# A change to a kernel

A Trainium2 kernel in raw Bass. Each change is traced through the code before it is run; then its result is given, and at the end why.

## The inputs

The reference program's inputs, by name, type and shape:

~~~text
x: float32 [625, 768]
src: int32 [10000]
dst: int32 [10000]
edge_type_4: int32 [10000]
L0_gnn_W1: float32 [4, 768, 768]
L0_gnn_root1: float32 [768, 768]
L0_gnn_b1: float32 [768]
L0_gnn_W2: float32 [4, 768, 768]
L0_gnn_root2: float32 [768, 768]
L0_gnn_b2: float32 [768]
L0_gnn_W3: float32 [4, 768, 768]
L0_gnn_root3: float32 [768, 768]
L0_gnn_b3: float32 [768]
L1_gnn_W1: float32 [768, 768]
L1_gnn_b1: float32 [768]
L1_gnn_W2: float32 [768, 768]
L1_gnn_b2: float32 [768]
L2_gnn_W1: float32 [768, 1024]
L2_gnn_a_src1: float32 [4, 256]
L2_gnn_a_dst1: float32 [4, 256]
L2_gnn_b1: float32 [1024]
L2_gnn_g1: float32 [1024]
L2_gnn_be1: float32 [1024]
L2_gnn_Wr1: float32 [768, 1024]
L2_gnn_br1: float32 [1024]
L2_gnn_W2: float32 [1024, 768]
L2_gnn_a_src2: float32 [1, 768]
L2_gnn_a_dst2: float32 [1, 768]
L2_gnn_b2: float32 [768]
L2_gnn_g2: float32 [768]
L2_gnn_be2: float32 [768]
L2_gnn_Wr2: float32 [1024, 768]
L2_gnn_br2: float32 [768]
L3_gnn_W1: float32 [768, 768]
L3_gnn_a_src1: float32 [8, 96]
L3_gnn_a_dst1: float32 [8, 96]
L3_gnn_b1: float32 [768]
L3_gnn_W2: float32 [768, 768]
L3_gnn_a_src2: float32 [1, 768]
L3_gnn_a_dst2: float32 [1, 768]
L3_gnn_b2: float32 [768]
~~~

## The kernel

This version passes the check below. Parts that the changes do not touch are left out, as marked.

~~~python
from contextlib import ExitStack
import concourse.bass as bass
from concourse import mybir
F32 = mybir.dt.float32
F32R = mybir.dt.float32r
BF16 = mybir.dt.bfloat16
FP16 = mybir.dt.float16
I32 = mybir.dt.int32
I16 = mybir.dt.int16
ALU = mybir.AluOpType
ACT = mybir.ActivationFunctionType
AX = mybir.AxisListType
N = 625
D = 768
E = 10000
BP = 125
NB = N // BP
KC = D // 128
# ... lines 19 to 34 left out
HID = 1024
HEADS2, C2 = 4, 256
HEADS3, C3 = 8, 96
# ... lines 38 to 45 left out
PIECES = [(0, 384), (384, 384)]
K8 = HID // 128
# ... lines 48 to 56 left out
WPITCH = HW + 2 * HEADS3
BASE_L1 = RLAYERS * L0_CHUNKS
BASE_L2 = BASE_L1 + 2 * gemm_chunks(KC, PIECES)
BASE_L2B = BASE_L2 + 2 * gemm_chunks(KC, PIECES1)
BASE_L3 = BASE_L2B + 2 * gemm_chunks(K8, PIECES)
NCHUNKS = BASE_L3 + 2 * gemm_chunks(KC, PIECES)
# ... lines 63 to 65 left out
class Attention:
    def __init__(self, before, heads, c, k, pieces, residual, chunk, loops, events, kept):
# ... lines 68 to 84 left out
        self.head0 = g.head0 + g.heads if g else 0
# ... lines 86 to 88 left out
        if residual:
            first = list(range(NB)) if g is None else [2, 0, 1, 3, 4]
# ... lines 91 to 107 left out
        self.out_banks = 2 if self.by_head else 3 if residual else 4
        self.p_ring, self.g_ring = 4, 2
        self.source0 = (0 if g.index == 0 else g.source0 + len(g.tiles)) if g else 0
    def free_count(self, i):
        last = [j for j in range(i) if self.banks[j] == self.banks[i]]
        return self.gemm0 + last[-1] + 1 if last else 0
    def parts_of_tile(self, j):
        return self.part0 + max(i for i, p in enumerate(self.parts) if p[1] == j) + 1
    def parts_of_turn(self, v):
        return self.part0 + max(i for i, p in enumerate(self.parts) if p[0] == v) + 1
    def blocks_of_turn(self, v):
        return self.tile0 * NB + min(4 * (v + 1), len(self.tiles) * NB)
    def turns_within(self, tiles):
        return self.turns if tiles == len(self.tiles) else tiles * NB // 4
    def pair_bank(self, h):
        return 5 if self.residual else 4 if self.by_head else 2
# ... lines 124 to 134 stand in the diff
A_ROWS = (("L2_gnn_a_src1", "L2_gnn_a_dst1"), ("L2_gnn_a_src2", "L2_gnn_a_dst2"),
          ("L3_gnn_a_src1", "L3_gnn_a_dst1"), ("L3_gnn_a_src2", "L3_gnn_a_dst2"))
PRE_RING = 4
def score_chunks():
    return [(i, p, k) for i, q in enumerate(LAYERS) for p in range(len(q.pieces)) for k in range(q.k)]
def score_slots():
    halves = [(1, 0, i) for i in range(H_UNITS)] + [(1, 1, i) for i in range(2 * NB, H_UNITS)]
    halves += [(2, 0, i) for i in range(1, H_UNITS)]
    chunks, table = list(range(len(PRE))), {}
    for at in halves:
        if chunks:
            n = 2 if PRE[chunks[0]][0] in (1, 3) else 1
            table[at], chunks = chunks[:n], chunks[n:]
    assert not chunks
    return table
PRE = score_chunks()
PRE_SLOTS = score_slots()
class Memory:
    def __init__(self, nc):
# ... lines 154 to 164 left out
        ah = xn + D * NB * 4
# ... lines 166 to 177 left out
        self.xn = at("x_nat", [128, NB, D], F32, xn)
# ... lines 179 to 185 left out
        self.bias0 = at("rgcn_bias", [128, RLAYERS, D], F32, bias)
# ... lines 187 to 238 left out
        self.before = at("strictly_before", [128, BP], BF16, tail + 3072)
# ... lines 240 to 256 left out
        self.xres = at("x_residual", [128, NB, D], F32, ah)
# ... lines 258 to 264 left out
        self.bias1 = at("gcn_bias", [128, 2, D], F32, bias)
        self.counts_f = at("counts_wide", [128, 2, N], F32, bias)
        self.al_neg2 = at("al_src_slope_negative", [128, NB, HEADS3], F32, bias + 5056)
# ... lines 268 to 278 left out
        self.par = [at("par0", [128, HID], F32, h), at("par1", [128, HID], F32, tail),
                    None, at("par3", [128, HID], F32, x + 40000)]
        self.dest0 = [at("dest_even", [128, HID], F32, ah + 56416 + 25024), self.par[3]]
        self.par0b = at("par0b", [128, D], F32, h + 3072)
        self.xh8 = at("x8T_hi", [128, K8, N], F32R, x)
        self.xl8 = at("x8T_lo", [128, K8, N], F32R, x + 20000)
        cols = small + 512
        self.al = at("al", [128, NB, 2 * HEADS3], F32, ah + 99008)
        (self.al_src2, self.al_max) = (at(n, [128, NB, HEADS3], F32, ah + 99008 + 320 + 160 * i) for i, n in enumerate(
            ("al_src_slope", "al_max")))
        self.row12 = at("row_steep_flat", [128, 2, NB, HEADS3], F32, bias + 8832)
        self.al_parts = at("al_parts", [128, NB * 2 * HEADS3], F32R, bias + 8832)
        self.row_sel = at("row_select", [128, HEADS3], F32R, bias + 9152)
        self.al_sum = at("al_sum", [128, NB, HEADS3], F32, ah + 99008 + 640)
        self.row1, self.row2 = self.row12[:, 0, :, :], self.row12[:, 1, :, :]
        self.al_steep = at("al_src_steep", [128, NB, HEADS3], F32, ah + 56416 + 23840)
# ... lines 295 to 304 left out
        self.pre_part = at("score_parts", [128, K8, 2], F32, ah + 15360 + 9216)
# ... lines 306 to 309 left out
def program(nc, x, src, dst, etype, weights, rgcn_bias, gcn_bias, vec, out):
    ctx = ExitStack()
    with ctx:
        nc.disable_value_cache = True
        mem = Memory(nc)
        ps = ctx.enter_context(nc.psum_tensor("psum", [128, 8 * 512], F32))
        def sem(name):
            return ctx.enter_context(nc.semaphore(name))
# ... lines 318 to 370 left out
        xT_lo_ready = sem("xT_lo_ready")
# ... lines 372 to 384 left out
        res_biased = sem("res_biased")
# ... lines 386 to 393 left out
        UNITS = 2 * NB
        T_L1 = UNITS * (1 + RLAYERS)
# ... lines 396 to 443 left out
                for t in range(GROUP):
                    out.append(("tile", s, t))
                    if (s, t) in WEIGHTS_AFTER:
                        out.append(("weights",) + WEIGHTS_AFTER[s, t])
                    if (s, t) in COPY_AFTER:
                        out.append(("copy",) + COPY_AFTER[s, t])
                    if t in ROOTS_AFTER[s]:
                        out.append(("root",) + roots.pop(0))
                    if s and t >= 14 and t % 5 == 4 and (t - 14) // 5 < NB:
                        out.append(("odd", s - 1, (t - 14) // 5))
                out.append(("sweep", s))
                if s < SWEEPS - 1:
                    out.append(("root",) + roots.pop(0))
            return out
        plan = adjacency_plan()
        block = ctx.enter_context(nc.Block())
        gemm_done = sem("gemm_done")
        gemm_read = sem("gemm_read")
        params_loaded = sem("params_loaded")
        b2_loaded = sem("b2_loaded")
        pre_loaded = [sem(f"pre_loaded{i}") for i in range(PRE_RING)]
        pre_rows_loaded = [sem(f"pre_rows_loaded{i}") for i in range(2)]
        pre_used = sem("pre_used")
        pre_sums = sem("pre_sums")
        sums_moved = sem("sums_moved")
        wa_ready = sem("wa_ready")
        al_split = sem("al_split")
        al_copied = sem("al_copied")
        al_turned = sem("al_turned")
        al_ready = sem("al_ready")
        row_sent = sem("row_sent")
        row_kept = sem("row_kept")
        max_done = sem("max_done")
        cols_ready = sem("cols_ready")
        flat_sent = sem("flat_sent")
        flat_kept = sem("flat_kept")
        pair_sent = sem("pair_sent")
        tile_scored = sem("tile_scored")
        tile_exp = sem("tile_exp")
        tile_ready = sem("tile_ready")
# ... lines 484 to 506 left out
        T_Q = [T_L1 + (1 + i) * UNITS for i in range(4)]
# ... lines 508 to 526 left out
        def made_by_vector(q, h, k):
            return scored(q, h, k) - LATE * (h if q is Q2 else HEADS3 if q is Q3 else 0)
        def made_late(h, k):
            return LATE * h + k - (NB - LATE) + 1
# ... lines 531 to 539 left out
        def turned_part(q, v, first, last):
            return bank(q.turn_banks[v % len(q.turn_banks)], (first - 4 * v) * BP, (last - 4 * v) * BP)
        def blocks(t):
            return t.rearrange("p (c n) -> p c n", c=NB)
        def head_out(h):
            return ps[0:BP, h % 2 * 512:h % 2 * 512 + NB * Q2.w].rearrange("p (m w) -> p m w", m=NB)
        def bias_strip(h):
            return mem.par[1][0:BP, h * C3:(h + 1) * C3].rearrange("p (a c) -> p a c", a=1).to_broadcast([BP, NB, C3])
        def strip(h):
            return mem.resid[0:BP, :, h * C3:(h + 1) * C3]
        def unit_bank(q, u):
            a, width = q.units[u]
            return bank(q.out_bank(u), 0, width)
        def dest0(b):
            return mem.dest0[b % 2][0:BP, :]
        X8_BANKS = [4, 3] * 3 + [5, 6, 7, 4]
        EXPS_AHEAD = [(), range(NB), (), range(2)]
# ... lines 557 to 563 stand in the diff
            return mem.br1[0][0:BP, a:a + width] if a < HW else mem.br1[1][0:BP, a - HW:a - HW + width]
        def feat(q, m, h0=0, h1=None):
            v = mem.feat[0:BP, 0:NB * q.heads * q.w].rearrange("p (m h w) -> p m h w", m=NB, h=q.heads)
            return v[:, m, h0:q.heads if h1 is None else h1, 0:q.c]
        def feat_flat(q, m, a, e):
            v = mem.feat[0:BP, 0:NB * q.heads * q.w].rearrange("p (m n) -> p m n", m=NB)
            return v[:, m, a:e]
        def features_of(q, piece):
            a, width = piece
            h, out = a // q.c, []
            while h * q.c < a + width:
                p, e = max(a, h * q.c), min(a + width, (h + 1) * q.c)
                out.append((h, p - h * q.c, e - h * q.c, p - a))
                h += 1
            return out
        def masks_at(layer, n):
# ... lines 580 to 593 left out
        def _(sp):
            for i, v in enumerate((src, dst, etype)):
                sp.dma_start(mem.edges_i[0:BP, i, :], v.rearrange("(p t) -> p t", t=ET)).then_inc(edges_loaded, 16)
            sp.dma_start(mem.xn[0:BP, :, :], x.rearrange("(m p) d -> p m d", p=BP)).then_inc(x_loaded, 16)
            sp.dma_start(mem.bias0[0:BP, :, :].rearrange("p l d -> p (l d)"),
                         rgcn_bias.rearrange("(a l) d -> a (l d)", a=1).to_broadcast([BP, RLAYERS * D])
# ... lines 600 to 611 left out
            for m in range(NB):
                sp.dma_start(mem.xres[0:BP, m, :], x.rearrange("(m p) d -> p m d", p=BP)[:, m, :]).then_inc(res_loaded, 16)
# ... lines 614 to 619 left out
            sp.dma_start(mem.bias1[0:BP, :, :].rearrange("p l d -> p (l d)"),
                         gcn_bias.rearrange("(a l) d -> a (l d)", a=1).to_broadcast([BP, 2 * D])
# ... lines 622 to 628 left out
            for m in range(NB - 1):
                sp.wait_ge(normed[5], m + 1)
                sp.dma_start(o[:, m, :], mem.xres[0:BP, m, :]).then_inc(stored, 16)
            sp.wait_ge(half_normed, 1)
            sp.dma_start(o[:, NB - 1, HW:D], mem.xres[0:BP, NB - 1, HW:D]).then_inc(stored, 16)
            sp.wait_ge(stored, 16 * (NB + 1))
        @block.gpsimd
        def _(pool):
# ... lines 637 to 742 left out
            def q0_gain(b):
                pool.wait_ge(normed[2], b + 1)
                nc.gpsimd.tensor_tensor(dest0(b), dest0(b), mem.par[1][0:BP, :], ALU.mult).then_inc(gained, 1)
# ... lines 746 to 753 left out
            pool.wait_ge(params_loaded, 16 * 3)
# ... lines 755 to 769 left out
            def skip_row(m):
                x = mem.xres[0:BP, m, :]
                nc.gpsimd.tensor_tensor(x, x, mem.par[3][0:BP, 0:D], ALU.add).then_inc(rows_added, 1)
            def q1_residual(m):
                r = mem.resid[0:BP, m, 0:D]
                pool.wait_ge(gemm_read, Q1.gemm0 + NB * (len(Q1.pieces) + 1) + m + 1)
                nc.gpsimd.tensor_tensor(r, r, mem.xres[0:BP, m, :], ALU.add).then_inc(bias_added, 1)
            def q1_gain(b):
                pool.wait_ge(normed[3], b + 1)
                nc.gpsimd.tensor_tensor(mem.xres[0:BP, b, :], mem.xres[0:BP, b, :], mem.par[0][0:BP, 0:D], ALU.mult
                                        ).then_inc(gained, 1)
            split_to(Q1.chunk + 24)
            pool.wait_ge(params_loaded, 16 * 7)
            nc.gpsimd.tensor_tensor(mem.par[3][0:BP, 0:D], mem.par[3][0:BP, 0:D], mem.par0b[0:BP, :], ALU.add
                                    ).then_inc(rows_added, 1)
            pool.wait_ge(rows_added, 1)
            for m in range(NB):
                skip_row(m)
            split_to(Q1.end)
            pool.wait_ge(rows_added, 1 + NB)
            for b in range(NB):
                if b == NB - 1:
                    split_to(Q1.end + 3)
                q1_residual(b)
                if b:
                    q1_gain(b - 1)
            split_to(Q1.end + 7)
            q1_gain(NB - 1)
            split_to(Q2.end + 8)
            pool.wait_ge(params_loaded, 16 * 8)
            pool.wait_ge(tile_ready, made_by_vector(Q1, 0, NB - 1))
            late_counts = [mem.counts_f[0:BP, 0, :], mem.counts_f[0:BP, 1, :], mem.par0b[0:BP, 0:N]]
# ... lines 802 to 809 stand in the diff
                    nc.gpsimd.tensor_tensor(t, t, counts, ALU.mult).then_inc(late_ready, 1)
            def unit_bias(h):
                pool.wait_ge(part_read, Q2.unit0 + h + 1)
                nc.gpsimd.tensor_tensor(strip(h), strip(h), bias_strip(h), ALU.add).then_inc(elu_in, 1)
            def unit_sum(h):
                e, t = mem.elu[0:BP, h % 2, :, :], strip(h)
                pool.wait_ge(elu_out, h + 1)
                nc.gpsimd.tensor_scalar(e, e, 1.0, -1.0, ALU.min, ALU.add).then_inc(elu_low, 1)
# ... lines 818 to 836 stand in the diff
                for i in range(2):
                    act.wait_ge(turned, u0 + (2 * m + i + 1))
                    u = unit(k, m, i)
                    nc.scalar.activation(unit_out(dst_hi, u), unit_in(turn_bank(2 * m + i, banks), u), func
                                         ).then_inc(xT_hi_ready, 1)
            act.wait_ge(consts_ready, 1)
            for r in range(NREL):
                ins = nc.scalar.activation(mem.cnt[:, r, NB - 1, :], mem.iota[:, :], ACT.Copy, scale=0.0)
            ins.then_inc(counts_cleared, 1)
            def read_bank(m):
                nc.scalar.activation(mem.packed[0:BP, m, 0:512], bank(m), ACT.Copy).then_inc(sweep_read, 1)
            def read_tails(s):
                act.wait_ge(sweep_done, s + 1)
                act.wait_ge(decoded, s * PER_SWEEP)
                nc.scalar.activation(mem.packed[0:BP, 0:4, 512:NC],
                                     bank(5).rearrange("p (m n) -> p m n", m=4)[:, :, 0:TAIL], ACT.Copy
# ... lines 853 to 885 left out
            def sources(tiles):
                act.wait_ge(negatives_ready, 1)
                at = MADE_BY_ACT.index(tiles[0])
                for i, (s, t) in enumerate(tiles):
# ... lines 890 to 894 left out
                for i, (s, t) in enumerate(tiles):
# ... lines 896 to 961 left out
            pre_order = list(PRE_SLOTS)
            def load_chunk(c):
# ... lines 964 to 966 left out
                if k == 0:
                    if n >= 2:
                        ends = [x for x, o in enumerate(PRE) if o[2] == LAYERS[o[0]].k - 1]
# ... lines 970 to 983 left out
            for m in range(NB):
                turn_hi(UNITS, KC, mem.xh, ACT.Relu, m, FIRST_BANKS)
            for l in range(1, RLAYERS):
# ... lines 987 to 997 left out
                if l < RLAYERS - 1:
                    for m in range(NB):
                        turn_hi(l * UNITS + UNITS, KC, mem.xh, ACT.Relu, m, WIDE_BANKS)
# ... lines 1001 to 1016 left out
            def x_res(m):
                return mem.xres[0:BP, m, :]
            in_steps((std(0), 0), (norm(0, x_nat, x_res), 1), (hi(T_L1 - UNITS, KC, mem.xh, banks=WIDE_BANKS), 2))
# ... lines 1020 to 1028 left out
            for layer in range(2):
                for n in range(2 * NB):
                    gcn_hi(layer, n)
                if layer == 0:
                    for p in range(UNITS):
                        turn_hi_g(p)
            def load_row(name, row, width):
                act.dma_start(row[0:BP, 0:width],
                              vec[name].rearrange("(a n) -> a n", a=1).to_broadcast([BP, width])
                              ).then_inc(params_loaded, 16)
# ... lines 1039 to 1050 left out
            def keep_flat(q, h):
                if apart(q, h):
                    act.wait_ge(flat_sent, h)
                else:
                    act.wait_ge(pair_sent, q.head0 + h - HEADS2 + 1)
# ... lines 1056 to 1060 left out
            def source_below(h, k):
                t = source_tile(Q2, h, k)
                act.wait_ge(tile_scored, scored(Q2, h, k))
                nc.scalar.activation(t, t, ACT.Relu, bias=mem.al_neg2[0:BP, k, h:h + 1], scale=-1.0).then_inc(below_zero, 1)
            def source_exp_below(h, k):
                t = source_tile(Q2, h, k)
                act.wait_ge(below_zero, made_late(h, k))
                nc.scalar.activation(t, t, ACT.Exp, scale=-1.0).then_inc(tile_exp, 1)
# ... lines 1069 to 1079 left out
            def feature_product(q, loads={}):
                n = len(q.pieces)
                for g, bank_ in enumerate(q.banks[0:NB * n]):
                    piece, m = g // NB, g % NB
                    if m == 0 and piece:
                        split_hi(q.chunk + (piece + 1) * q.k + 8)
                    elif g == NB - 1:
                        split_hi(q.chunk + WRING)
                    act.wait_ge(gemm_done, q.gemm0 + g + 1)
                    if g < NB:
                        ins = nc.scalar.activation(mem.al[0:BP, m, 0:2 * q.heads], bank(bank_, HW, HW + 2 * q.heads), ACT.Copy)
                        if g == NB - 1:
                            ins.then_inc(al_ready, 1)
                    a, width = q.pieces[piece % n]
                    b = bank(bank_, 0, width)
                    if a % q.c == 0 and width % q.c == 0:
                        ins = nc.scalar.activation(feat(q, m, a // q.c, (a + width) // q.c),
                                                   b.rearrange("p (h c) -> p h c", c=q.c), ACT.Copy)
                    else:
                        for h, p, e, off in features_of(q, (a, width)):
                            ins = nc.scalar.activation(feat_flat(q, m, h * q.w + p, h * q.w + e),
                                                       b[:, off:off + e - p], ACT.Copy)
                    ins.then_inc(gemm_read, 1)
                    if g == NB - 1:
                        act.wait_ge(al_turned, q.index + 1)
                        w, a = 2 * q.heads, row_col(q)
                        nc.scalar.activation(mem.al_T[0:w, 0:4 * BP], ps[0:w, a:a + 4 * BP], ACT.Copy)
                        nc.scalar.activation(mem.al_T[0:w, 4 * BP:N], ps[0:w, a + 512:a + 512 + BP], ACT.Copy).then_inc(al_copied, 1)
                        if q.index:
                            split_hi(q.chunk + q.k + 10)
                            if not q.by_head:
                                keep_flat(q, 0)
                            for k in EXPS_AHEAD[q.index]:
                                source_exp(q, 0, k)
                        else:
                            split_hi(q.chunk + q.k + 8)
                    elif piece == 1 and q is Q2 and m == 2:
                        keep_flat(q, 0)
                    elif piece == 1 and q is Q3 and m < NB - len(EXPS_AHEAD[3]):
                        source_exp(q, 0, len(EXPS_AHEAD[3]) + m)
                    if g in loads:
                        load_row(*loads[g])
                    if m == NB - 1:
                        for step, h in q.kept_after.get(piece, ()):
                            split_hi(q.chunk + q.k + step + 7)
                            keep_row(h)
# ... lines 1126 to 1149 left out
            par = mem.par
            act.wait_ge(out_done, OUT_L1 + NB)
            act.wait_ge(sums_moved, 1)
            for args in (("L2_gnn_b1", par[0], HID), ("L2_gnn_g1", par[1], HID)):
                load_row(*args)
            in_steps((std(1), 0), (hi(T_Q[0], KC, mem.xh), 1), (norm(1, x_nat, x_res), 0))
            split_hi(Q0.chunk + KC + 4)
            act.wait_ge(counts_kept, 1)
            def load_part(name, row, a, width, done):
                act.dma_start(row[0:BP, 0:width],
                              vec[name][a:a + width].rearrange("(a n) -> a n", a=1).to_broadcast([BP, width])
                              ).then_inc(done, 16)
            load_part("L2_gnn_br1", mem.br1[0], 0, HW, params_loaded)
            feature_product(Q0)
            split_hi(Q0.chunk + 26)
            act.wait_ge(max_done, HEADS2 * NB)
            load_part("L2_gnn_br1", mem.br1[1], HW, HID - HW, br1_loaded)
# ... lines 1167 to 1173 left out
            load_row("L2_gnn_be1", par[0], HID)
# ... lines 1175 to 1179 left out
            for j in range(4 * NB + 7):
# ... lines 1181 to 1191 left out
                if j - 1 in X8_AT:
                    turn_hi_unit(T_Q[1], K8, mem.xh8, X8_AT[j - 1], X8_BANKS)
# ... lines 1194 to 1196 left out
            load_part("L2_gnn_b2", par[1], 0, D, b2_loaded)
            split_hi(Q0.end + AHEAD)
            feature_product(Q1, {NB - 1: ("L2_gnn_br2", par[3], D), NB + 1: ("L2_gnn_be2", mem.par0b, D),
                                 NB + 3: ("L2_gnn_g2", par[0], D)})
            def q1_read(b, half):
# ... lines 1202 to 1204 left out
                out_scaled(Q1, 2 * b + half, mem.xres[0:BP, b, a:a + HW])
            split_hi(Q1.chunk + 25)
            for i in range(NB + 1):
                residual_read(Q1, i)
            for s in range(NB + 2):
                if s + 1 < NB:
                    residual_read(Q1, NB + s + 1)
                if s == NB - 1:
                    split_hi(Q1.end + 7)
                if s < NB:
                    q1_read(s, 0)
                elif s == NB:
                    split_hi(Q1.end + AHEAD)
                if 0 <= s - 2 < NB:
                    turn_hi(T_Q[2], KC, mem.xh, ACT.Copy, s - 2)
                if 0 <= s - 1 < NB:
                    std(4)(s - 1)
                    norm(4, x_res, x_res)(s - 1)
                if s < NB:
                    q1_read(s, 1)
                    std(3)(s)
# ... lines 1226 to 1232 stand in the diff
                else:
                    act.wait_ge(last_biased, 1)
                if h >= 2:
                    act.wait_ge(layer_ready, NB + h - 1)
                nc.scalar.activation(mem.elu[0:BP, h % 2, :, :], strip(h), ACT.Exp).then_inc(elu_out, 1)
                if h < LAST:
                    nc.scalar.activation(strip(h), strip(h), ACT.Relu).then_inc(elu_pos, 1)
            def turn_hi_x3(n):
                m, i = X3_UNITS[n]
                u = unit(KC, m, i)
                act.wait_ge(turned, T_Q[3] + n + 1)
                nc.scalar.activation(unit_out(mem.xh, u), unit_in(X3_BANKS[n], u), ACT.Copy).then_inc(xT_hi_ready, 1)
            def head_read(h):
                act.wait_ge(z_ready, len(Q0.units) + NB + h + 1)
                for m in range(NB):
                    ins = nc.scalar.activation(strip(h)[:, m, :], head_out(h)[:, m, 0:C3], ACT.Copy,
                                               scale=mem.z[0:BP, m, h % 2:h % 2 + 1])
                ins.then_inc(part_read, 1)
            def head_exps(h):
# ... lines 1252 to 1258 stand in the diff
            head_exps(0)
            for h in range(HEADS3):
                if h == LAST:
                    for n in range(NB):
                        turn_hi_x3(n)
                if h:
                    head_read(h - 1)
                if h + 1 < HEADS3:
                    keep_flat(Q2, h + 1)
                    head_exps(h + 1)
                if h:
                    elu_exp(h - 1)
                split_hi(min(chunks_split[0] + 3, Q2.end + AHEAD))
# ... lines 1272 to 1278 stand in the diff
                norm(5, x_nat, x_res)(s)
            std(5)(NB - 1)
            norm(5, lambda m: x_nat(m)[:, 0:HW], lambda m: x_res(m)[:, 0:HW])(NB - 1)
            act.wait_ge(normed[5], NB)
            act.dma_start(out.rearrange("(m p) d -> p m d", p=BP)[:, NB - 1, 0:HW], mem.xres[0:BP, NB - 1, 0:HW]
                          ).then_inc(stored, 16)
        @block.vector
        def _(dve):
            steps = [0]
            def link(ins):
                steps[0] += 1
                ins.then_inc(vchain, 1)
                dve.wait_ge(vchain, steps[0])
            def turn_lo(u0, k, dst_hi, dst_lo, relu, m, banks=RING_BANKS):
                for i in range(2):
                    dve.wait_ge(xT_hi_ready, u0 + (2 * m + i + 1))
# ... lines 1295 to 1301 left out
                    ins.then_inc(xT_lo_ready, 1)
            dve.wait_ge(edges_loaded, 48)
            for i, t in enumerate((mem.src_f, mem.dst_f, mem.typ_f)):
# ... lines 1305 to 1343 left out
            def fill(b):
# ... lines 1345 to 1355 left out
                for k, data in enumerate((mem.key_h, mem.code_h)):
# ... lines 1357 to 1509 left out
            def x_nat(m, a=0, e=D):
                return mem.xn[0:BP, m, a:e]
            def x_res(m, a=0, e=D):
                return mem.xres[0:BP, m, a:e]
# ... lines 1514 to 1575 left out
            def weight_sum(raw, row, out):
# ... lines 1577 to 1580 left out
                return nc.vector.tensor_tensor_reduce(
                    out=mem.pre_out[:, n % 2, 0:raw.shape[-1]], in0=raw, in1=row, scale=1.0, scalar=0.0,
# ... lines 1583 to 1701 left out
            for m in range(NB):
                lo(UNITS, relu=True, banks=FIRST_BANKS)(m)
            dve.wait_ge(xT_lo_ready, 2 * UNITS)
            extra_columns()
            for l in range(1, RLAYERS):
# ... lines 1707 to 1712 left out
                if l < RLAYERS - 1:
                    in_steps((lambda m: root_sum(l, 1, m), 0),
                             (lo(l * UNITS + UNITS, relu=True, banks=WIDE_BANKS), 1))
                    dve.wait_ge(xT_lo_ready, (l + 2) * UNITS)
# ... lines 1717 to 1722 left out
            in_steps((rgcn_out, 0), (shift(0), 1), (lo(T_L1 - UNITS, banks=WIDE_BANKS), 2))
            dve.wait_ge(xT_lo_ready, T_L1)
# ... lines 1725 to 1728 left out
            def masks(n):
# ... lines 1730 to 1734 left out
                row = bank(7, 0, e - a)
                nc.vector.tensor_scalar(mem.mask_loop[0:BP, m, a:e], row, 0.0, NEG, ALU.is_equal, ALU.mult)
                ins = nc.vector.tensor_scalar(mem.mask_plain[0:BP, m, a:e], row, 0.0, NEG, ALU.is_equal, ALU.mult)
                if a <= m * BP < e:
                    link(ins)
                    link(nc.vector.tensor_tensor(mem.diag[0:BP, :], row[:, m * BP - a:m * BP - a + BP],
# ... lines 1741 to 1759 left out
            def turn_lo_g(p):
                dve.wait_ge(xT_hi_ready, T_L1 + p + 1)
                u = unit(KC, *G_UNITS[p])
                nc.vector.scalar_tensor_tensor(unit_out(mem.xl, u), unit_in(G_BANKS[p], u), 0.0,
                                               unit_out(mem.xh, u).bitcast(F32), ALU.max, ALU.subtract
                                               ).then_inc(xT_lo_ready, 1)
            for layer in range(2):
                for n in range(NB):
                    gcn_h_lo(layer, n)
                for m in range(NB):
                    gcn_h_lo(layer, NB + m)
                    n = gcn_sums(layer, 0, m, mem.bias1[0:BP, layer, 0:HW])
                    if layer:
                        dve.wait_ge(out_read, n)
                        res_first_half(m, mem.bias1[0:BP, 1, HW:D])
                if layer == 0:
                    for m in range(NB):
                        gcn_sums(0, 1, m, mem.bias1[0:BP, 0, HW:D])
                        for p in G_BEHIND[m]:
                            turn_lo_g(p)
                    turn_lo_g(UNITS - 1)
                    dve.wait_ge(xT_lo_ready, T_L1 + UNITS)
# ... lines 1782 to 1787 left out
            in_steps((gcn_out, 0), (shift(1), 0), (lo(T_Q[0]), 1))
# ... lines 1789 to 1813 left out
            def largest(q, h, m):
# ... lines 1815 to 1817 left out
                elif m == 0:
                    dve.wait_ge(row_sent, q.head0 + h + 1)
                done = (q.head0 + h) * NB + m
# ... lines 1821 to 1827 left out
            def columns(q, h):
                dve.wait_ge(max_done, (q.head0 + h + 1) * NB)
# ... lines 1830 to 1834 left out
                ins.then_inc(cols_ready, 1)
            parts_made = {q.index: 0 for q in LAYERS}
            def probs(q, tiles):
                cnt = mem.cnt_loop if q.loops else mem.ctot
                end = [i for i, part in enumerate(q.parts) if part[0] < q.turns_within(tiles)][-1] + 1
# ... lines 1840 to 1854 left out
            def score(q, h, k):
                if k == 0:
                    dve.wait_ge(pair_sent, q.head0 + h - HEADS2 + 1)
                    dve.wait_ge(flat_kept, q.head0 + h - HEADS2 + 1)
# ... lines 1859 to 1863 left out
            def finish(q, h, k):
                cnt, t = mem.cnt_loop if q.loops else mem.ctot, source_tile(q, h, k)
                dve.wait_ge(tile_exp, scored(q, h, k))
                nc.vector.scalar_tensor_tensor(t, t, 1.0, cnt[0:BP, k, 0:N], ALU.min, ALU.mult).then_inc(tile_ready, 1)
# ... lines 1868 to 1878 left out
            def lo_unit(u0, k, dst_hi, dst_lo, n, banks):
                dve.wait_ge(xT_hi_ready, u0 + n + 1)
                u = unit(k, n // 2, n % 2)
                nc.vector.tensor_tensor(unit_out(dst_lo, u), unit_in(turn_bank(n, banks), u), unit_out(dst_hi, u).bitcast(F32),
                                        ALU.subtract).then_inc(xT_lo_ready, 1)
# ... lines 1884 to 1886 left out
            def q0_out(b):
                t, r = dest0(b), mem.resid[0:BP, b, :]
                dve.wait_ge(gained, b + 1)
                dve.wait_ge(params_loaded, 16 * 4)
                link(nc.vector.tensor_tensor(t, t, mem.par[0][0:BP, :], ALU.add))
                dve.wait_ge(bias_added, 11 + b)
                nc.vector.scalar_tensor_tensor(r, t, 0.0, r, ALU.max, ALU.add).then_inc(layer_ready, 1)
            def steep_or_flat(q, j):
                h, b = q.tiles[j]
                dve.wait_ge(cols_ready, h + 1)
# ... lines 1897 to 1901 left out
            def q0_feature_bias(p):
                dve.wait_ge(gemm_read, Q0.gemm0 + NB * (p + 1))
                f = mem.feat[0:BP, 0:NB * Q0.heads * Q0.w].rearrange("p (m n) -> p m n", m=NB)
                for h, u, v, off in features_of(Q0, Q0.pieces[p]):
                    t = f[:, :, h * Q0.w + u:h * Q0.w + v]
                    b = mem.par[0][0:BP, h * C2 + u:h * C2 + v].rearrange("p (a c) -> p a c", a=1).to_broadcast([BP, NB, v - u])
                    nc.vector.tensor_tensor(t, t, b, ALU.add).then_inc(feat_biased, 1)
            def q1_feature_bias(m):
                dve.wait_ge(gemm_read, Q1.gemm0 + NB * len(Q1.pieces))
                f = feat_flat(Q1, m, 0, D)
                nc.vector.tensor_tensor(f, f, mem.par[1][0:BP, 0:D], ALU.add).then_inc(feat_biased, 1)
            scores_begin(Q0)
            dve.wait_ge(params_loaded, 16 * 3)
# ... lines 1915 to 1922 left out
            for j in range(4 * NB + 7):
# ... lines 1924 to 1943 left out
                if j - 1 in X8_AT:
                    lo_unit(T_Q[1], K8, mem.xh8, mem.xl8, X8_AT[j - 1], X8_BANKS)
            def q1_stat(b, half):
                dve.wait_ge(part_read, Q1.unit0 + 2 * b + half + 1)
                a = 0 if half else HW
                return stat(b, 1 - half, x_res(b, a, a + HW))
            def q1_out(b):
                t = x_res(b)
                dve.wait_ge(gained, NB + b + 1)
                link(nc.vector.tensor_tensor(t, t, mem.resid[0:BP, b, 0:D], ALU.add))
                stat(b, 0, x_res(b, 0, HW))
                link(stat(b, 1, x_res(b, HW, D)))
                var(4, b)
            scores_begin(Q1)
            scores_of(Q1, 0)
            for step in (score, finish):
                for k in range(NB):
                    step(Q1, 0, k)
# ... lines 1962 to 1964 left out
            for s in range(NB + 2):
                if s < NB:
                    dve.wait_ge(part_done, Q1.unit0 + 2 * s + 1)
                    inverse(mem.z[0:BP, s, 0:1], bank(Q1.out_bank(2 * s), HW, HW + 1), False).then_inc(z_ready, 1)
                    q1_stat(s, 0)
                if 0 <= s - 2 < NB:
                    turn_lo(T_Q[2], KC, mem.xh, mem.xl, False, s - 2)
# ... lines 1972 to 1982 left out
                inverse(mem.z[0:BP, :, h % 2], head_out(h)[:, :, C3], True).then_inc(z_ready, 1)
            def last_head():
                e, t, z = mem.elu[0:BP, LAST % 2, :, :], strip(LAST), mem.z[0:BP, :, LAST % 2:LAST % 2 + 1]
                dve.wait_ge(part_done, Q2.unit0 + HEADS3)
                link(inverse(mem.z[0:BP, :, LAST % 2], head_out(LAST)[:, :, C3], True))
                link(nc.vector.tensor_tensor(t, head_out(LAST)[:, :, 0:C3], z.to_broadcast([BP, NB, C3]), ALU.mult))
                nc.vector.tensor_tensor(t, t, bias_strip(LAST), ALU.add).then_inc(last_biased, 1)
                dve.wait_ge(elu_out, HEADS3)
                link(nc.vector.tensor_scalar(e, e, 1.0, -1.0, ALU.min, ALU.add))
                nc.vector.scalar_tensor_tensor(t, t, 0.0, e, ALU.max, ALU.add).then_inc(last_ready, 1)
            def turn_lo_x3(n):
                m, i = X3_UNITS[n]
                u = unit(KC, m, i)
                dve.wait_ge(xT_hi_ready, T_Q[3] + n + 1)
                nc.vector.tensor_tensor(unit_out(mem.xl, u), unit_in(X3_BANKS[n], u), unit_out(mem.xh, u).bitcast(F32),
                                        ALU.subtract).then_inc(xT_lo_ready, 1)
# ... lines 1999 to 2007 stand in the diff
            head_scores(0)
# ... lines 2009 to 2016 stand in the diff
                    head_scores(h + 1)
            for n in range(NB):
                turn_lo_x3(n)
            last_head()
            for n in range(NB, 2 * NB):
                turn_lo_x3(n)
            dve.sem_inc(part_read, 1)
            def last_half(b, half):
                dve.wait_ge(part_done, Q3.unit0 + 2 * b + half + 1)
                a = 0 if half else HW
                t = mem.xn[0:BP, b, a:a + HW]
                dve.wait_ge(res_biased, b + 1)
                link(nc.vector.scalar_tensor_tensor(t, bank(Q3.out_bank(2 * b + half), 0, HW), mem.z[0:BP, b, 0:1],
                                                    x_res(b, a, a + HW), ALU.mult, ALU.add))
                dve.sem_inc(part_read, 1)
                return stat(b, 1 - half, t)
            scores_begin(Q3)
            scores_of(Q3, 0)
            for k in range(NB):
                score(Q3, 0, k)
                if k:
                    finish(Q3, 0, k - 1)
            finish(Q3, 0, NB - 1)
            for s in range(NB):
                dve.wait_ge(part_done, Q3.unit0 + 2 * s + 1)
                link(inverse(mem.z[0:BP, s, 0:1], bank(Q3.out_bank(2 * s), HW, HW + 1), True))
# ... lines 2043 to 2050 left out
        def _(pe):
            def of(t):
                return lambda m, c: t[0:BP, m, c * 128:(c + 1) * 128]
            def turn(k, column, u0, m, banks=RING_BANKS):
                for i in range(2):
                    q = 2 * m + i
                    used = [p for p in range(q) if turn_bank(p, banks) == turn_bank(q, banks)]
                    if used:
                        pe.wait_ge(xT_lo_ready, u0 + used[-1] + 1)
                    b = turn_bank(q, banks) * 512
                    for j, (c, _) in enumerate(unit(k, m, i)):
# ... lines 2062 to 2078 left out
            def aggregate(counts, s, slot, i, after_gemm, free=None, width=HW):
                pe.wait_ge(h_lo_ready, i + 1)
                p = span(s)
                for m in range(NB):
                    if s == 0 and free is not None:
                        pe.wait_ge(out_read, free + m + 1)
                    o, a = bank(m, 0, width), counts[0:p, s, nodes(m)]
# ... lines 2086 to 2092 left out
            def over_piece(counts, r, a, e):
                for s in range(NB):
                    ins = nc.tensor.matmul(ps[0:BX, 7 * 512:7 * 512 + e - a], mem.pick[0:BP, s, 0:BX],
                                           counts(s)[:, a:e], start=(s == 0), stop=(s == NB - 1))
                ins.then_inc(over_done, 1)
            def gcn_sum(layer, f, m):
                if m == 0:
                    pe.wait_ge(h_lo_ready, H_L1 + layer * 2 * NB + (f + 1) * NB)
                    if layer == 0 and f == 0:
                        pe.wait_ge(xT_lo_ready, T_L1)
# ... lines 2103 to 2167 left out
            def begin_first():
# ... lines 2169 to 2171 left out
                pe.wait_ge(xT_lo_ready, UNITS)
# ... lines 2173 to 2176 left out
            def begin_sweep(s):
                for i, b in enumerate((5, 6, 0, 1, 2, 3, 4)):
# ... lines 2179 to 2221 left out
            def over(n, counts, a, e):
# ... lines 2223 to 2226 left out
                over_piece(counts, n, a, e)
# ... lines 2228 to 2256 left out
            def product(l, f, i):
# ... lines 2258 to 2260 left out
                if l == 1 and f == 0 and i < 2:
                    pe.wait_ge(xT_lo_ready, UNITS + 2 * (i + 1))
# ... lines 2263 to 2267 left out
            def agg(l, f, i):
# ... lines 2269 to 2276 left out
                if l and f == 0 and i == 0:
                    pe.wait_ge(xT_lo_ready, (l + 1) * UNITS)
# ... lines 2279 to 2306 left out
            def turn_out(l):
                def stage(m):
                    pe.wait_ge(root_read, (l - 1) * 2 * NB + NB + m + 1)
                    turn(KC, of(mem.xn), l * UNITS + UNITS, m, WIDE_BANKS)
                    if m == NB - 2:
                        pe.wait_ge(xT_lo_ready, l * UNITS + UNITS + 2)
                        product(l + 1, 0, 0)
                return stage
            def turn_normed(n, u0, banks=RING_BANKS):
                def stage(m):
                    pe.wait_ge(normed[n], m + 1)
                    turn(KC, of(mem.xres), u0, m, banks)
                return stage
            def gcn_product(layer, f, s):
# ... lines 2321 to 2324 left out
                elif layer == 0 and n == 2:
                    pe.wait_ge(xT_lo_ready, T_L1 - UNITS + 7)
                elif layer == 0:
                    pe.wait_ge(root_read, (RLAYERS - 1) * 2 * NB - 1 + n)
                if layer == 0 and f == 0:
                    pe.wait_ge(xT_lo_ready, T_L1 - UNITS + 2 * (s + 1))
                elif f == 0:
                    pe.wait_ge(xT_lo_ready, T_L1 + max(G_UNITS.index((s, 0)), G_UNITS.index((s, 1))) + 1)
# ... lines 2333 to 2340 left out
            for m in range(NB):
                pe.wait_ge(out_read, OUT_L - NB + (NB if m == 3 else m + 1))
                turn(KC, of(mem.xn), UNITS, m, FIRST_BANKS)
# ... lines 2344 to 2350 left out
            def turn_first(m):
                if m >= NB - 2:
                    gcn_product(0, 0, m - (NB - 2))
                turn_normed(0, T_L1 - UNITS, WIDE_BANKS)(m)
# ... lines 2355 to 2366 left out
            def gcn_turn(p):
# ... lines 2368 to 2370 left out
                if used:
                    pe.wait_ge(xT_lo_ready, T_L1 + used[-1] + 1)
# ... lines 2373 to 2375 left out
                for j, (c, _) in enumerate(unit(KC, m, i)):
# ... lines 2377 to 2382 left out
            for layer in range(2):
                for s in range(NB):
                    if layer or s >= 2:
                        gcn_step(layer, 0, s)
                    if layer and s == 0:
                        gcn_turn(UNITS - 1)
# ... lines 2389 to 2397 left out
            def first_piece(q, xh, xl, u0, m):
                pe.wait_ge(xT_lo_ready, u0 + (NB + m + 1 if q.index == 3 else 2 * (m + 1)))
# ... lines 2400 to 2450 left out
            def send_row(q, h):
                if h == 0:
                    pe.wait_ge(al_copied, q.index + 1)
                else:
                    pe.wait_ge(max_done, (q.head0 + h) * NB)
                w = 2 * q.heads
                for p, e, a, z in score_pieces(row_col(q)):
                    one, row = mem.row_sel[0:w, h:h + 1], mem.al_T[0:w, a:z]
                    if (z - a) % 2:
                        one, row = one.bitcast(F32), row.bitcast(F32)
                    ins = nc.tensor.matmul(ps[0:BP, p:e], one.to_broadcast([w, BP]), row, start=True, stop=True)
                ins.then_inc(row_sent, 1)
            def send_columns(q, h):
                pe.wait_ge(cols_ready, q.head0 + h + 1)
# ... lines 2465 to 2468 left out
                for i in (1, 0):
                    for m in range(NB):
                        row = mem.row12[0:BP, i, m, h:h + 1]
                        ins = nc.tensor.matmul(pair_row(q, h, i)[:, m, 0:BP], row.to_broadcast([BP, BP]),
# ... lines 2473 to 2533 left out
            def sum_head(h, first, end):
# ... lines 2535 to 2538 left out
                for k in range(first, end):
                    if k >= NB - LATE:
# ... lines 2541 to 2552 left out
            def turn_x3(n):
# ... lines 2554 to 2557 left out
                else:
                    pe.wait_ge(layer_ready, NB + 4)
                    pe.wait_ge(max_done, (Q2.head0 + HEADS3) * NB)
# ... lines 2561 to 2563 left out
                if used:
                    pe.wait_ge(xT_lo_ready, T_Q[3] + used[-1] + 1)
                b = X3_BANKS[n] * 512
                for j, (c, _) in enumerate(unit(KC, m, i)):
                    ins = nc.tensor.transpose(ps[:, b + j * BP:b + (j + 1) * BP], of(mem.resid)(m, c), mem.ident[0:BP, 0:BP])
                ins.then_inc(turned, 1)
            def chunks_and_scores(q, xh, xl):
                def events(p):
                    for what, h in q.events.get(p, ()):
                        if what == "scores":
                            turn_scores(q)
                        elif what == "row":
# ... lines 2576 to 2590 left out
            def turn_unit(column, u0, n, k, banks):
                used = [p for p in range(n) if turn_bank(p, banks) == turn_bank(n, banks)]
                if used:
                    pe.wait_ge(xT_lo_ready, u0 + used[-1] + 1)
                b = turn_bank(n, banks) * 512
                for j, (c, _) in enumerate(unit(k, n // 2, n % 2)):
                    ins = nc.tensor.transpose(ps[:, b + j * BP:b + (j + 1) * BP], column(n // 2, c), mem.ident[0:BP, 0:BP])
                ins.then_inc(turned, 1)
            def q0_begin(m):
                first_piece(Q0, mem.xh, mem.xl, T_Q[0], m)
            turn_q0 = turn_normed(1, T_Q[0])
# ... lines 2602 to 2611 left out
            def turn_x8(n):
# ... lines 2613 to 2615 left out
                turn_unit(of(mem.resid), T_Q[1], n, K8, X8_BANKS)
# ... lines 2617 to 2628 left out
            def q1_first(m):
                first_piece(Q1, mem.xh8, mem.xl8, T_Q[1], m)
# ... lines 2631 to 2639 left out
            chunks_and_scores(Q1, mem.xh8, mem.xl8)
            def turn_x2(m):
                if m == 0:
                    pe.wait_ge(tile_scored, scored(Q1, 0, NB - 1))
                turn_normed(4, T_Q[2])(m)
            def q2_first(m):
                first_piece(Q2, mem.xh, mem.xl, T_Q[2], m)
            for i in range(NB + 1):
                residual_unit(Q1, mem.xh8, mem.xl8, i)
            for b in range(NB):
                if b + 1 < NB:
                    residual_unit(Q1, mem.xh8, mem.xl8, NB + b + 1)
                sum_tile(Q1, b, (lambda: turn_x2(b - 2)) if b >= 2 else None)
# ... lines 2653 to 2660 left out
            for h in range(HEADS3):
# ... lines 2662 to 2664 left out
                if h + 3 < HEADS3:
# ... lines 2666 to 2669 left out
            def q3_half(i, m):
                width = HW + 2 * Q3.heads
                o = bank(Q3.banks[m], 0, width)
                pe.wait_ge(xT_lo_ready, T_Q[3] + i * NB + m + 1)
                if i == 0 and m == 0:
                    pe.wait_ge(wa_ready, Q3.index + 1)
# ... lines 2676 to 2678 left out
                for j in range(i * (KC // 2), (i + 1) * (KC // 2)):
                    if m == 0:
                        pe.wait_ge(w_lo_ready, Q3.chunk + j + 1)
                    slot = (Q3.chunk + j) % WRING
# ... lines 2683 to 2695 left out
            chunks_and_scores(Q3, mem.xh, mem.xl)
            for j in range(NB):
                sum_tile(Q3, j)
# ... lines 2699 to 2708 left out
def weight_stream(i):
    import numpy as np
    chunks = []
    for layer in "123":
        w, root = i["L0_gnn_W" + layer], i["L0_gnn_root" + layer]
        rel = [w[r] for r in range(NREL)]
        if layer == "1":
            chunks += lay_chunks([(root, PIECES)])
        for piece in PIECES:
            for m in rel if layer == "1" else rel + [root]:
                chunks += lay_chunks([(m, [piece])])
    for n in ("L1_gnn_W1", "L1_gnn_W2"):
        chunks += lay_chunks([(i[n], PIECES)])
    for n in ("L2_gnn_W1", "L2_gnn_Wr1"):
        chunks += lay_chunks([(i[n], PIECES1)])
    for n in ("L2_gnn_W2", "L2_gnn_Wr2"):
        chunks += lay_chunks([(i[n], PIECES)])
    for n in ("L3_gnn_W1", "L3_gnn_W2"):
        chunks += lay_chunks([(i[n], PIECES)])
    return np.ascontiguousarray(np.stack(chunks))
VECTORS = ["L2_gnn_a_src1", "L2_gnn_a_dst1", "L2_gnn_b1", "L2_gnn_g1", "L2_gnn_be1", "L2_gnn_br1",
           "L2_gnn_a_src2", "L2_gnn_a_dst2", "L2_gnn_b2", "L2_gnn_g2", "L2_gnn_be2", "L2_gnn_br2",
           "L3_gnn_a_src1", "L3_gnn_a_dst1", "L3_gnn_b1", "L3_gnn_a_src2", "L3_gnn_a_dst2", "L3_gnn_b2"]
def kernel(**inputs):
# ... lines 2733 to 2748 left out
    out = nc.dram_tensor("out_dram", (N, D), F32, kind="ExternalOutput").ap()
# ... lines 2750 to 2752 left out
~~~

## The check

Each version is built for the chip and then run in the instruction-level simulator with its race detector on. The run must end, and the outputs must be finite and agree with the reference within bounds. A version can fail by a data race, a semaphore race, a deadlock, NaN or inf, wrong values, a read of memory that it has not written, or a refusal by the build. The simulator fills memory that was never written with NaN and refuses most reads of bytes that still belong to an earlier tile.

## Change 1, to the kernel above

~~~diff
--- before.py
+++ after.py
@@ -124,11 +124,12 @@
     def out_bank(self, u):
         return u % self.out_banks
 PAIR_EVENTS = {3: (("scores", 0),), 6: (("row", 0),), 16: (("send", 0),)}
+LONG_EVENTS = {3: (("scores", 0),), 6: (("row", 0),), 22: (("send", 0),)}
 HEAD_EVENTS = {2: (("scores", 0),), 5: (("row", 0),), 14: (("row", 1),), 23: (("row", 2),), 26: (("send", 0),)}
 Q0 = Attention(None, HEADS2, C2, KC, PIECES1, True, BASE_L2, True,
                {4: (("scores", 0),), 10: (("row", 0),), 20: (("row", 1),), 35: (("row", 2),), 50: (("row", 3),)},
                {0: ((1, 0), (4, 1)), 1: ((7, 2), (10, 3))})
-Q1 = Attention(Q0, 1, D, K8, PIECES, True, BASE_L2B, True, PAIR_EVENTS, {})
+Q1 = Attention(Q0, 1, D, K8, PIECES, True, BASE_L2B, True, LONG_EVENTS, {})
 Q2 = Attention(Q1, HEADS3, C3, KC, PIECES, False, BASE_L3, False, HEAD_EVENTS, {})
 Q3 = Attention(Q2, 1, D, KC, PIECES, False, BASE_L3 + 2 * KC, False, PAIR_EVENTS, {})
 LAYERS = (Q0, Q1, Q2, Q3)
@@ -557,7 +558,7 @@
         X3_UNITS = [(m, i) for i in range(2) for m in range(NB)]
         X3_BANKS = [2, 3, 4, 5, 6, 7, 5, 6, 7, 5]
         LAST = HEADS3 - 1
-        LATE = 3
+        LATE, COLUMNS_AT, FINISH_AT = 3, 2, 2
         Q0_BESIDE = {0: (4,), 1: (5,), 2: (6,), 3: (7,), 4: (8,), 5: (9,), 6: (10,), 7: (11,), 8: (12,), 10: (13,), 12: (14,)}
         X8_AT = {13: 0, 14: 1, 15: 2, 16: 3, 17: 4, 18: 5, 20: 6, 21: 7, 24: 8, 25: 9}
         def br1_row(a, width):
@@ -802,8 +803,13 @@
             for i, t in enumerate(late_counts):
                 nc.gpsimd.tensor_copy(t, mem.ctot[0:BP, NB - LATE + i, 0:N]).then_inc(rows_added, 1)
             pool.wait_ge(rows_added, 1 + NB + LATE)
-            def late_products(h):
-                for i, counts in enumerate(late_counts):
+            pool.wait_ge(params_loaded, 16 * 9)
+            pool.wait_ge(xT_lo_ready, T_Q[2] + UNITS)
+            for m in range(NB):
+                r = mem.xres[0:BP, m, :]
+                nc.gpsimd.tensor_tensor(r, r, mem.par[0][0:BP, 0:D], ALU.add).then_inc(res_biased, 1)
+            def late_products(h, a, e):
+                for i, counts in list(enumerate(late_counts))[a:e]:
                     k = NB - LATE + i
                     t = source_tile(Q2, h, k)
                     pool.wait_ge(tile_exp, scored(Q2, h, k))
@@ -818,19 +824,15 @@
                 pool.wait_ge(elu_low, h + 1)
                 pool.wait_ge(elu_pos, h + 1)
                 nc.gpsimd.tensor_tensor(t, t, e, ALU.add).then_inc(layer_ready, 1)
-            late_products(0)
+            late_products(0, 0, LATE)
             for h in range(LAST):
-                late_products(h + 1)
-                unit_bias(h)
+                late_products(h + 1, 0, 1)
                 if h:
                     unit_sum(h - 1)
+                late_products(h + 1, 1, LATE)
+                unit_bias(h)
             unit_sum(LAST - 1)
             split_to(NCHUNKS)
-            pool.wait_ge(params_loaded, 16 * 9)
-            pool.wait_ge(cols_ready, Q3.head0 + 1)
-            for m in range(NB):
-                r = mem.xres[0:BP, m, :]
-                nc.gpsimd.tensor_tensor(r, r, mem.par[1][0:BP, 0:D], ALU.add).then_inc(res_biased, 1)
         @block.scalar
         def _(act):
             def turn_hi(u0, k, dst_hi, func, m, banks=RING_BANKS):
@@ -1226,7 +1228,7 @@
                     norm(3, x_res, x_res)(s)
             load_row("L3_gnn_b1", par[1], D)
             split_hi(Q1.end + AHEAD)
-            feature_product(Q2)
+            feature_product(Q2, {NB - 1: ("L3_gnn_b2", par[0], D)})
             def elu_exp(h):
                 if h < LAST:
                     act.wait_ge(elu_in, h + 1)
@@ -1252,7 +1254,9 @@
                 for k in range(NB - LATE):
                     source_exp(Q2, h, k)
                 source_below(h, NB - LATE)
-                for k in range(NB - LATE, NB):
+                source_exp_below(h, NB - LATE)
+                source_below(h, NB - LATE + 1)
+                for k in range(NB - LATE + 1, NB):
                     if k + 1 < NB:
                         source_below(h, k + 1)
                     source_exp_below(h, k)
@@ -1272,7 +1276,6 @@
             elu_exp(LAST)
             for n in range(NB, 2 * NB):
                 turn_hi_x3(n)
-            load_row("L3_gnn_b2", par[1], D)
             feature_product(Q3)
             for s in range(NB - 1):
                 std(5)(s)
@@ -1999,9 +2002,12 @@
             scores_begin(Q2)
             def head_scores(h):
                 for k in range(NB):
-                    if k == NB - 1 and h + 2 < HEADS3:
+                    if k == COLUMNS_AT and h + 2 < HEADS3:
                         columns(Q2, h + 2)
                     score(Q2, h, k)
+                    if k == FINISH_AT:
+                        for i in range(NB - LATE):
+                            finish(Q2, h, i)
             scores_of(Q2, 0)
             scores_of(Q2, 1)
             maxima(Q2, 2)
@@ -2009,8 +2015,6 @@
             for h in range(HEADS3):
                 if h:
                     head_z(h - 1)
-                for k in range(NB - LATE):
-                    finish(Q2, h, k)
                 if h + 3 < HEADS3:
                     maxima(Q2, h + 3)
                 if h + 1 < HEADS3:
~~~

### Trace

1. The hunks, in order.
 - `LONG_EVENTS` moves Q1's `("send", 0)` from event 16 to 22 (`pair_sent` on PE).
 - The constants become `LATE, COLUMNS_AT, FINISH_AT = 3, 2, 2`.
 - Pool: the residual bias moves ahead of the Q2 head loop, reads `par[0]` instead of `par[1]`, and waits on `params_loaded` 144 and `xT_lo_ready`. It touches `xres` and `res_biased`.
 - Pool: `late_products` takes a range, and `unit_sum(h - 1)` moves between its two parts. The old tail block goes, with its `cols_ready` wait.
 - ACT: `L3_gnn_b2` is loaded into `par[0]` inside `feature_product(Q2)` at g = 4.
 - ACT: `source_exp_below(h, 2)` is issued before `source_below(h, 3)`.
 - ACT: the late `load_row("L3_gnn_b2", par[1], D)` goes.
 - DVE: `columns(Q2, h + 2)` moves from k = 4 to k = 2, and `finish` of tiles 0 and 1 moves into `head_scores`.

2. Q1's send at 22. ACT at g = 4 of Q1 does `split_hi(q.chunk + q.k + 10)`, then `keep_flat(q, 0)`, which needs `pair_sent`. Can PE need something from ACT beyond that before event 22? The loop numbering events is left out. Q2, with k = 6, uses events up to 26, so the index cannot be its 12 chunks; tile steps of later pieces would fit. At five tiles per chunk, event 22 falls in chunk 4 of the second piece, chunk 12 overall, below the 18 already split. Nothing printed shows a cycle, but the numbering is unseen.

3. Bytes of `par[0]`. It is at `h`, and D floats take h..h+3072. `par0b` begins at `h + 3072`, so the copied counts in `par0b[0:BP, 0:N]` do not overlap. Can the new load overwrite L2_gnn_g2 before `q1_gain(4)` has read it? DVE's `q1_out(4)` waits `dve.wait_ge(gained, NB + b + 1)` = 10, then gives the statistic for `norm(4)`. ACT runs that norm before it leaves the Q1 loop, and the load is later on ACT. The old reader is therefore finished. Other tenants at `h` lie in unprinted lines.

4. `xres` written earlier. Could Pool add b2 before PE has transposed the layer input? The wait `pool.wait_ge(xT_lo_ready, T_Q[2] + UNITS)` follows every lo subtraction, each of which followed `xT_hi_ready`, itself following `turned` of its PE transpose. `norm(4)` wrote before those transposes. The later DVE reader waits `res_biased`, b + 1. This closes.

5. Count `params_loaded` now, since its ninth load has moved. Issue order on ACT: b1 and g1 (32), br1 part 0 (48), be1 (64), br2, be2 and g2 (112), `load_row("L3_gnn_b1", par[1], D)` (128), and L3_gnn_b2 at g = 4 of Q2 (144). The parts for br1's second half and L2_gnn_b2 use `br1_loaded` and `b2_loaded`.
 Pool has `pool.wait_ge(params_loaded, 16 * 8)` before the new `16 * 9`. Is the eighth DMA known complete when the ninth is issued? Between them ACT runs `split_hi(Q1.end + AHEAD)`, the waits on `gemm_done` and `al_turned`, copies, and `split_hi(q.chunk + q.k + 10)`. The only printed wait for 128 is Pool's. No printed line makes ACT's ninth issue depend on it.

6. Could Pool's wait precede the ninth issue by another route? Q2 has 12 chunks, so Q2.end = chunk + 12. Pool runs `split_to(Q2.end + 8)`, to chunk + 20, before its wait. ACT at g = 4 has split only to chunk + 16, and reaches `split_hi(q.chunk + (piece + 1) * q.k + 8)` = chunk + 20 at g = 5, after `load_row(*loads[g])` for g = 4. If Pool's split consumes ACT's hi half (its body is left out), Pool reaches the wait only after the ninth issue. In neither case is the wait ordered before that issue.
 The counter then stands at 112 with two DMAs outstanding. Value 128 can be 16 from the eighth, or for example 10 from the eighth and 6 from the ninth. The Trainium skill's DMA page says completion is not FIFO per issuing engine, and that two DMAs in flight sharing one semaphore let a wait pass before the earlier one has landed. Sharing the ACT queue does not settle it.

7. Was the old code ordered? There the ninth load followed `elu_exp(LAST)` on ACT, which waits `layer_ready` NB + 6, counts that Pool makes in `unit_sum` after its 128 wait. The ninth increment was therefore after that wait. The change removes this chain. The same holds for the pair before: the eighth load follows `norm(4)`, hence `gained`, hence Pool's wait for 112.

8. Does the later wait for 144 repair it? It comes before `unit_bias` reads `par[1]` and before the add reads `par[0]`, so the data are protected: all nine DMAs are complete at 144. The wait for 128 itself can still be met by different increments. The finding is a semaphore race, not stale values.

9. Pool's new order. For h = 0: late(1) tile 2, late(1) tiles 3 and 4, `unit_bias(0)`. For h = 1: late(2) tile 2, `unit_sum(0)`, the rest, `unit_bias(1)`. `unit_sum(0)` needs `elu_out` 1; ACT issues `elu_exp(0)` in iteration 1 after `head_exps(2)`, needing `elu_in` 1 from the previous Pool iteration. For h = 6: late(7), `unit_sum(5)`, `unit_bias(6)`, which waits for `head_read(6)` in ACT iteration 7. That needs `head_z(6)`, which DVE issues in its iteration 7. No cycle appears in the printed lines.

10. ACT's reordering. `made_late(0, 2)` = 1, met by the first `source_below`. Then tile 3 goes below; at k = 3 tile 4 goes below and exp waits for 2; at k = 4 exp waits for 3. `tile_exp` still rises in order k = 0..4. This closes.

11. DVE. `finish(h, 0)` and `finish(h, 1)` after score 2 wait `tile_exp` from ACT's `source_exp`, which needs scores 0 and 1 only. ACT's `head_read(h - 1)` before it needs `head_z(h - 1)`, already issued by DVE. `columns(h + 2)` follows `maxima(h + 2)` and writes other head columns. PE's wait lines in `send_columns` are partly left out, so the reuse of its pair banks cannot be fully closed.

12. Weighing. The head-loop changes show no cycle, and the `par[0]` and `xres` accesses are ordered by `gained` and `xT_lo_ready`. The certain defect is on `params_loaded`: Pool's wait for 128 with both the eighth and ninth loads unconfirmed, whatever the timing. The forecast is that the race detector reports a semaphore race there. The remaining doubt is a hidden wait on ACT or a checker that accepts same-queue order.

Verdict before the run: it fails with a semaphore race (chance of passing: 17 in 100).

### Result

The version failed with a semaphore race.

~~~text
SemaphoreRace: Pool (I-1052) waits for semaphore $202 params_loaded >= 128, which can be met by Activation (I-2820) (incremented it to 128) and also by Activation (I-2860) (incremented it to 144): on hardware the wait may pass after either.
~~~

## Trying a fix

Steps 5 to 7 already found this fault. Pool (I-1052) is the wait for `params_loaded` >= 128; Activation (I-2820) fits the `L3_gnn_b1` load and I-2860 the moved `L3_gnn_b2` load. The repair makes Pool's first wait after 112 count both, at 144, dropping the duplicate.

~~~diff
--- before.py
+++ after.py
@@ -798,5 +798,5 @@
             q1_gain(NB - 1)
             split_to(Q2.end + 8)
-            pool.wait_ge(params_loaded, 16 * 8)
+            pool.wait_ge(params_loaded, 16 * 9)
             pool.wait_ge(tile_ready, made_by_vector(Q1, 0, NB - 1))
             late_counts = [mem.counts_f[0:BP, 0, :], mem.counts_f[0:BP, 1, :], mem.par0b[0:BP, 0:N]]
@@ -804,5 +804,4 @@
                 nc.gpsimd.tensor_copy(t, mem.ctot[0:BP, NB - LATE + i, 0:N]).then_inc(rows_added, 1)
             pool.wait_ge(rows_added, 1 + NB + LATE)
-            pool.wait_ge(params_loaded, 16 * 9)
             pool.wait_ge(xT_lo_ready, T_Q[2] + UNITS)
             for m in range(NB):
~~~

At 144 both outstanding loads are counted and no later printed load increments the semaphore, so one total meets the wait. Both rows have landed before Pool reads them. The wait now precedes the count copies, but the ninth load depends on no printed result of those copies, and Pool already waited for 144 just after them. The remaining risk is a left-out wait for 128 or a fault in the moved head-loop work that this message hid. Chance of passing: 77 in 100.

The patched version passed the check.

The run confirms that one wait for 144, which needs all nine loads, leaves `params_loaded` unambiguous; the patched version was not run on a chip. It orders more than needed: the three copies of `late_counts` read neither bias row, yet now wait for the ninth load, giving up that overlap. Deleting the wait for 128 and keeping the later 144 would avoid this, though no run tried it.

## Why change 1 failed

A wait for at least a count is sound only if each increment that it does not count, but that could stand in for one it does, is ordered after the wait or after the increments it does count. The ninth load's increment was ordered after neither. The message reports the two increments that can meet the wait, and the Trainium skill's DMA page warns of this case: DMAs in flight that share a semaphore can let a wait pass early.

Before the change the ninth load stood behind `elu_exp(LAST)`, whose `layer_ready` wait needs increments of `unit_sum`, which Pool issues after its 128 wait.

By the code only the checker objects in the failing version: Pool copies only counts between its two waits.

The trace in hindsight. Steps 5 to 7 decided it: the two loads in flight and the lost `layer_ready` chain. The message bears out their totals, and with them that no left-out ACT wait orders the ninth load.

Step 11 is off by one: ACT runs `head_exps(h)` in its iteration h - 1, after `head_read(h - 2)`, so `finish(h, 0)` stands behind `head_z(h - 2)`; `head_z(h - 1)` is issued by DVE only after `head_scores(h)`. Its conclusion that these finishes make no cycle still holds.

Step 2's chunk arithmetic is a guess, since the event loop is left out. Step 6's "split only to chunk + 16" and its order of Pool's split rest on the unprinted `WRING`, `AHEAD` and split bodies; the finding does not need them. Step 11's pair banks were left open.

The patched version keeps the moved send and the reordered columns and finishes, so those doubts are settled in the simulator only. The trace named no second fault, and the run showed none.

To carry over. When a load is moved earlier on a semaphore that other loads share, check that its increment is still ordered after the consumer's wait for the preceding count, or after the increments which that wait counts; a later wait for the full total may protect the data, but it does not make the earlier wait unambiguous.
